# A change to a kernel

A Trainium2 kernel in raw Bass. Each change is traced through the code before it is run; then its result is given, and at the end why.

## The inputs

From the reference program:

~~~python
kernel_name = 'mk_early_fusion_d1_tok_img768_r4_755968'
~~~

The reference program's inputs, by name, type and shape:

~~~text
x: float32 [32, 64, 64, 3]
txt: float32 [32, 32, 192]
L0_tok_W: float32 [768, 192]
L0_tok_b: float32 [192]
L0_tok_pos_emb: float32 [16, 192]
L0_attn_Wq: float32 [192, 192]
L0_attn_bq: float32 [192]
L0_attn_Wk: float32 [192, 192]
L0_attn_bk: float32 [192]
L0_attn_Wv: float32 [192, 192]
L0_attn_bv: float32 [192]
L0_attn_Wo: float32 [192, 192]
L0_attn_bo: float32 [192]
L0_ffn_gate_w: float32 [8, 192]
L0_ffn_w13: float32 [8, 1024, 192]
L0_ffn_w2: float32 [8, 192, 512]
L0_ffn_norm_w: float32 [8, 192]
~~~

## The kernel

This version passes the check below. Parts that the changes do not touch are left out, as marked.

~~~python
from contextlib import ExitStack
import numpy as np
import concourse.bass as bass
from concourse import mybir
F32 = mybir.dt.float32
F32R = mybir.dt.float32r
BF16 = mybir.dt.bfloat16
U32 = mybir.dt.uint32
ALU = mybir.AluOpType
ACT = mybir.ActivationFunctionType
AX = mybir.AxisListType
P = 128
B, IMG, PATCH, CH = 32, 64, 16, 3
NPATCH = (IMG // PATCH) ** 2
PDIM = PATCH * PATCH * CH
PK = PDIM // P
NTXT = 32
S = NPATCH + NTXT
D = 192
D0, D1 = P, D - P
HEADS, HD = 12, 16
N = B * S
HALF = 64
GROUPS = 4
GT = 3
GP = 4
NT = GROUPS * GT
NPAIR = GROUPS * GP
GTOK = GT * P
E, H = 8, 512
# ... lines 31 to 46 stand in the diff
SMALL = SPARE0 + SPP
# ... lines 48 to 57 left out
        at = (np.arange(P) + i * P) % S
# ... lines 59 to 62 left out
    for lo in (0, HALF):
# ... lines 64 to 81 left out
def projected(j):
    i, g = j % GP, j // GP
    t = {2: GT * g, 3: GT * g + 1, 0: GT * g - 1}.get(i)
    return t if t is not None and 0 <= t < NT else None
def last_tile(j):
# ... lines 87 to 93 stand in the diff
        def sb(name, shape, dt=F32):
            return ctx.enter_context(nc.sbuf_tensor(name, shape, dt))
        def sem(name):
            return ctx.enter_context(nc.semaphore(name))
        idle_sb = sb("idle_sb", [P, 512], BF16)
        ident_sb = sb("ident_sb", [P, P])
        rope_sb = sb("rope_sb", [P, GT, 2, D])
        mask_sb = sb("mask_sb", [P, S])
        maskb_sb = sb("maskb_sb", [P, S], BF16)
        identb_sb = sb("identb_sb", [P, P], BF16)
        small_sb = sb("small_sb", [P, SMALL])
        orderf_sb = sb("orderf_sb", [P, P])
        before_sb = sb("before_sb", [P, P], BF16)
        every_sb = sb("every_sb", [P, P], BF16)
# ... lines 108 to 115 stand in the diff
        wv0_sb = sb("wv0_sb", [P, D])
        wv1_sb = sb("wv1_sb", [D1 + 1, D])
        wo0_sb = sb("wo0_sb", [P, D + E])
        wo1_sb = sb("wo1_sb", [D1 + 1, D + E])
        wot0_sb = sb("wot0_sb", [P, D + 1])
        wot1_sb = sb("wot1_sb", [D1, D + 1])
        gate_sb = sb("gate_sb", [P, 2, E])
        gatec_sb = sb("gatec_sb", [P, 2, E])
        early = sb("early", [P, PK * B * NPATCH])
        patch_sb = early[:, :].rearrange("p (k n) -> p k n", k=PK)
        rawa_sb = early[:, 0:2 * H]
        rawb_sb = early[:, 2 * H:4 * H]
        blank = sb("blank", [P, SPP * ROW])
        zero_sb = blank[:, :].rearrange("p (a r) -> p a r", r=ROW)
# ... lines 130 to 137 left out
        zs = keys[0:CR, 0:E * CC * ROW].rearrange("p (e c r) -> p e c r", e=E, c=CC)
        h_all = sb("h_all", [P, NT, D])
# ... lines 140 to 155 left out
        pr = sb("pr", [P, 2, HEADS, HALF])
        pT = sb("pT", [P, 2, HEADS // 2, P])
        rden = sb("rden", [P, HEADS])
        att = sb("att", [P, D])
# ... lines 160 to 168 stand in the diff
        top = sb("top", [P, NT, E])
        choice = sb("choice", [P, NT, E], U32)
        chosen = sb("chosen", [P, GT, 2])
        hot = sb("hot", [P, GT, 2, E])
        hots = sb("hots", [P, GT, E], BF16)
        count = sb("count", [P, E])
        pos = sb("pos", [P, GT, E])
        posk = sb("posk", [P, GT, 2, E])
        pk = sb("pk", [P, GT * 2])
        base = sb("base", [P, GT * 2])
        over = sb("over", [P, GT * 2])
        gapd = sb("gapd", [P, GT])
        ratio = sb("ratio", [P, GT])
        total = sb("total", [P, GT])
        wts = sb("wts", [P, GT, 2])
        wk = sb("wk", [P, GT, 2, E])
        slot = sb("slot", [P, NT * 2], U32)
        wah = sb("wah", [P, 2, 2 * H], F32R)
        wal = sb("wal", [P, 2, 2 * H], F32R)
        wbh = sb("wbh", [P, 2, 2 * H], F32R)
        wbl = sb("wbl", [P, 2, 2 * H], F32R)
# ... lines 190 to 196 left out
        sc = [ctx.enter_context(nc.psum_tensor(f"scores{i}", [P, 2, 512], F32)) for i in range(2)]
        b4 = ctx.enter_context(nc.psum_tensor("bank4", [P, 512], F32))
        b5 = ctx.enter_context(nc.psum_tensor("bank5", [P, 512], F32))
        b6 = ctx.enter_context(nc.psum_tensor("bank6", [P, 512], F32))
        b7 = ctx.enter_context(nc.psum_tensor("bank7", [P, 512], F32))
# ... lines 202 to 208 stand in the diff
        s_rope = [sem(f"rope_phase{i}_in") for i in range(GT)]
        s_mask = sem("mask_in"); s_order = sem("order_in")
        s_wv = [sem("wv0_in"), sem("wv1_in")]
        s_wo = [sem("wo0_in"), sem("wo1_in")]
        s_wot = [sem("wot0_in"), sem("wot1_in")]
        s_gatew = [sem("gate0_in"), sem("gate1_in")]
        s_ptok_in = sem("patch_tokens_placed")
# ... lines 216 to 224 stand in the diff
        s_xn = sem("xn_ready"); s_xt = sem("xn_turned"); s_xT = sem("xT_ready")
        s_qkp = sem("qk_product"); s_std = sem("std1_ready"); s_rot = sem("rope_parts")
# ... lines 227 to 229 left out
        s_sc = sem("scores"); s_mx = sem("maximum_ready"); s_sh = sem("scores_shifted"); s_exp = sem("exp_ready")
# ... lines 231 to 237 stand in the diff
        s_gap = sem("logit_gap"); s_ratio = sem("ratio_ready"); s_slot = sem("slot_ready")
        s_disp = sem("slots_written")
        s_raw = [sem("w13_in_even"), sem("w13_in_odd")]; s_w2 = [sem("w2_in_even"), sem("w2_in_odd")]
        s_nw = [sem(f"norm_w{i}_in") for i in range(3)]
        s_zs = [sem(f"rows_of_expert{e}_in") for e in range(E)]
        s_zn = sem("z_scaled"); s_zt = sem("z_turned"); s_zh = sem("z_high"); s_z = sem("z_ready")
        s_wh = sem("weights_high"); s_wl = sem("weights_rest")
        s_up = sem("up_product"); s_silu = sem("silu_ready"); s_hT = sem("hidden_ready")
        s_down = sem("down_product"); s_xw = sem("x_weighted"); s_yw = sem("y_weighted")
        s_tok = sem("token_index"); s_add = sem("added")
        block = ctx.enter_context(nc.Block())
# ... lines 249 to 261 stand in the diff
            sp.dma_start(wot0_sb[:, :], wot[0:P, :]).then_inc(s_wot[0], 16)
            sp.dma_start(wot1_sb[:, :], wot[P:D, :]).then_inc(s_wot[1], 16)
            sp.dma_start(wo0_sb[:, 0:D], wo[0:P, :]).then_inc(s_wo[0], 16)
# ... lines 265 to 278 left out
            def load_w13(e):
                at = s_raw[e % 2]
                sp.dma_start(rawa_sb, w13[e * D:e * D + P, :]).then_inc(at, 16)
                for lo in (0, D1):
                    sp.dma_start(rawb_sb[lo:lo + D1, :], w13[e * D + P:(e + 1) * D, :]).then_inc(at, 16)
            def load_w2(e):
                sp.dma_start(w2_sb[:, e % 2, :, :],
                             w2[e * H:(e + 1) * H, :].rearrange("(m p) d -> p m d", p=P)).then_inc(s_w2[e % 2], 16)
            load_w13(0)
            load_w2(0)
# ... lines 289 to 320 stand in the diff
                pe.transpose(bank[0:D1, P:2 * P], xn[:, D0:D], ident_sb[:, :]).then_inc(s_xt, 1)
# ... lines 322 to 398 left out
            def project(t):
                pe.wait_ge(s_oT, pairs_for(t))
                g, lo = (t // GT) % 2, (t % GT) * P
                pe.matmul(b6[:, 0:D + E], oT0[:, g, lo:lo + P], wo0_sb[:, :], start=True, stop=False)
# ... lines 403 to 408 stand in the diff
                        pe.matmul(bank[:, i * E:(i + 1) * E], every_sb[:, :], hots[:, q, :], start=(q == 0), stop=False)
                    pe.matmul(bank[:, i * E:(i + 1) * E], before_sb[:, :], hots[:, i, :], start=(i == 0), stop=True)
                for q in range(n):
# ... lines 412 to 430 stand in the diff
            pe.wait_ge(s_patch_rest, 16)
# ... lines 432 to 464 stand in the diff
                    v_product(j)
# ... lines 466 to 477 left out
                if i == 1:
                    v_product(j)
# ... lines 480 to 496 stand in the diff
                    pe.wait_ge(s_z, 2 * e)
                for n, bank in enumerate((b4, b5)):
                    for c in range(CC):
                        mm = pe.transpose(bank[:, c * CR:(c + 1) * CR], zn[:, c, n * P:(n + 1) * P],
                                          ident_sb[0:CR, 0:CR])
                    mm.then_inc(s_zt, 1)
            def expert(e):
# ... lines 504 to 543 left out
                else:
# ... lines 545 to 550 left out
                    pe.wait_ge(s_hT, MH * (e + 1))
                    for c in range(2):
# ... lines 553 to 575 stand in the diff
                act.copy(xT0[:, g, lo:lo + P], bank[:, 0:P])
                act.copy(xT1[0:D1, g, lo:lo + P], bank[0:D1, P:2 * P]).then_inc(s_xT, 1)
# ... lines 578 to 616 left out
            def weight(b):
# ... lines 618 to 625 stand in the diff
            for j in range(NPAIR + 1):
# ... lines 627 to 632 stand in the diff
                        act.wait_ge(s_wog, 1)
                        act.copy((wo0_sb, wo1_sb)[n][:, D:D + E], b6[0:w, n * E:(n + 1) * E]).then_inc(s_wogc, 1)
# ... lines 635 to 644 left out
                if i in (1, 2) and j < NPAIR:
# ... lines 646 to 659 stand in the diff
                if e >= 2:
                    act.wait_ge(s_up, MH * (e - 1))
# ... lines 662 to 674 stand in the diff
                    act.wait_ge(s_yw, CC * e)
                for c in range(CC):
                    ins = act.mul(xw[:, c, :], zs[:, e, c, 0:D], zs[:, e, c, W_COL + e:W_COL + e + 1])
# ... lines 678 to 685 stand in the diff
                    act.wait_ge(s_up, MH * e + m + 1)
                    if e >= 1 or m >= 2:
                        act.wait_ge(s_hT, MH * e + m - 1)
# ... lines 689 to 696 left out
        def _(dve):
# ... lines 698 to 702 left out
            dve.memset(vbd[:, :, :, :, :, :], 0.0).then_inc(s_pre, 1)
# ... lines 704 to 722 stand in the diff
                for t in tiles:
                    ins = dve.bn_stats(stats[:, t - lo, :], h_all[:, t, :])
                stat[0] += 1
                ins.then_inc(s_stat, 1)
                dve.wait_ge(s_stat, stat[0])
                for t in tiles:
                    ins = dve.bn_aggr(mv[:, t, :], stats[:, t - lo, :])
                stat[0] += 1
                ins.then_inc(s_stat, 1)
                dve.wait_ge(s_stat, stat[0])
                dve.tensor_scalar(ve1[:, lo:hi], mv[:, lo:hi, 1], LN_EPS, None, ALU.add).then_inc(s_var1, 1)
            def deviation(tiles, n):
                lo, hi = tiles[0], tiles[-1] + 1
                dve.wait_ge(s_rstd1, n + 1)
                dve.tensor_tensor(std1[:, lo:hi], ve1[:, lo:hi], rstd1[:, lo:hi], ALU.mult).then_inc(s_std, 1)
            def norm1(t):
                if t >= 1:
                    dve.wait_ge(s_xt, t)
                dve.tensor_scalar(xn[:, :], h_all[:, t, :], mv[:, t:t + 1, 0], rstd1[:, t:t + 1],
                                  ALU.subtract, ALU.mult).then_inc(s_xn, 1)
            def rotate(t):
# ... lines 744 to 759 left out
                for k in range(2):
                    ins = dve.tensor_tensor(rs4[:, :, :, k], pairs[:, :, :, 1 - k],
# ... lines 762 to 786 left out
            def link(ins):
# ... lines 788 to 815 stand in the diff
                    dve.wait_ge(s_slot, b)
                dve.wait_ge(s_choice, hi)
                link(dve.tensor_copy(chosen[:, 0:n, :], choice[:, lo:hi, 0:2]))
                ex = small_sb[:, EXP0:EXP0 + E].unsqueeze(1).to_broadcast([P, 2 * n, E])
                link(dve.tensor_tensor(hot[:, 0:n, :, :].rearrange("p a b e -> p (a b) e"), ex,
# ... lines 821 to 851 stand in the diff
                dve.tensor_tensor(h_all[:, t, :], sc[t // 2][:, t % 2, 0:D], h_all[:, t, :], ALU.add).then_inc(s_hin, 1)
                dve.wait_ge(s_hin, t + 1)
                statistics((t,), t)
# ... lines 855 to 881 stand in the diff
                if j < NPAIR:
                    shift(j)
                t = projected(j - 1)
                if t is not None:
# ... lines 886 to 918 stand in the diff
                    dve.wait_ge(s_zt, 2 * e)
                dve.tensor_copy(tok[:, e, :], zs[:, e, :, ID_COL]).then_inc(s_tok, 1)
                rms = zs[:, e, :, RMS_COL:RMS_COL + 1]
# ... lines 922 to 934 stand in the diff
                dve.scalar_tensor_tensor(z0l[:, par, :], b4[:, 0:CAP], nw0_sb[:, e:e + 1],
                                         z0h[:, par, :].bitcast(F32), ALU.mult, ALU.subtract).then_inc(s_z, 1)
                dve.wait_ge(s_zh, 2 * e + 2)
                low = z1[D1:P, par, :]
                dve.scalar_tensor_tensor(low, b5[D1:P, 0:CAP], nw1_sb[D1:P, e:e + 1],
                                         low.bitcast(F32), ALU.mult, ALU.subtract).then_inc(s_z, 1)
# ... lines 941 to 948 stand in the diff
                more = e + 1 < E
# ... lines 950 to 973 left out
        def _(pool):
            pool.memset(keys[:, 0:4 * 4 * GTOK], 0.0).then_inc(s_kzero, 1)
            def rstd(tiles, n):
                lo, hi = tiles[0], tiles[-1] + 1
                pool.wait_ge(s_var1, n + 1)
                pool.tensor_tensor(rstd1[:, lo:hi], ve1[:, lo:hi], small_sb[:, POW0:POW0 + hi - lo],
                                   ALU.pow).then_inc(s_rstd1, 1)
            def rotated(t):
                pool.wait_ge(s_rot, t + 1)
                if t >= 1:
                    pool.wait_ge(s_kt, t)
                pool.tensor_tensor(kk[:, 0:D], rc[:, D:2 * D], rs[:, D:2 * D], ALU.add)
                pool.tensor_tensor(kk[:, D:2 * P], rc[:, D + D0:2 * D], rs[:, D + D0:2 * D], ALU.add).then_inc(s_k, 1)
                if t >= 1:
                    pool.wait_ge(s_qt, t)
                def four(x):
                    return x[:, 0:P].rearrange("p (j par d) -> p par j d", par=2, d=HD)
                def two(x):
                    return x[:, P:D].rearrange("p (j par d) -> p par j d", par=2, d=HD)
                pool.tensor_tensor(qp[:, 0:288].rearrange("p (par x) -> p par x", x=144)[:, :, 0:P].rearrange(
                    "p par (j x) -> p par j x", x=32)[:, :, :, 0:HD], four(rc), four(rs), ALU.add)
                pool.tensor_tensor(qp[:, 256:416].rearrange("p (par x) -> p par x", x=80)[:, :, 0:64].rearrange(
# ... lines 996 to 1020 stand in the diff
            pool.wait_ge(s_ids, 1)
# ... lines 1022 to 1032 stand in the diff
                    pool.wait_ge(s_disp, 16)
# ... lines 1034 to 1036 left out
            for e in range(E):
# ... lines 1038 to 1040 left out
                for c in range(CC):
                    pool.wait_ge(s_yw, CC * e + c + 1)
                    pool.indirect_dma_start(
                        out=out, out_offset=bass.IndirectOffsetOnAxis(ap=tok[:, e, c:c + 1], axis=0),
# ... lines 1045 to 1051 stand in the diff
           L0_ffn_norm_w):
    import concourse.bacc as bacc
    from concourse.bass_utils import run_bass_kernel_spmd
    g = IMG // PATCH
# ... lines 1056 to 1067 stand in the diff
            np.concatenate([a["L0_attn_bq"], a["L0_attn_bk"], np.zeros(E, np.float32)])[None, :]], axis=0),
# ... lines 1069 to 1087 left out
~~~

## The check

Each version is built for the chip and then run in the instruction-level simulator with its race detector on. The run must end, and the outputs must be finite and agree with the reference within bounds. A version can fail by a data race, a semaphore race, a deadlock, NaN or inf, wrong values, a read of memory that it has not written, or a refusal by the build. The simulator fills memory that was never written with NaN and refuses most reads of bytes that still belong to an earlier tile.

## Change 1, to the kernel above

~~~diff
--- before.py
+++ after.py
@@ -31,16 +31,16 @@
 MH = H // P
 CAP = -(-5 * 2 * N // (4 * E))
 CC, CR = 4, CAP // 4
-ROW = D + E + 3
-W_COL, ID_COL, RSTD_COL, RMS_COL = D, D + E, D + E + 1, D + E + 2
+ROW = D + E + 2
+W_COL, ID_COL, RMS_COL = D, D + E, D + E + 1
 SPP = E * CAP // P
 FAR = 1.0e5
 LN_EPS, RMS_EPS = 1e-5, 1e-6
 assert CAP == 480 and N == 1536 and GTOK == 2 * S * GP
 ORDER = [0, 2, 4, 6, 1, 3, 5, 7, 8, 10, 9, 11]
 VCOLS = np.concatenate([np.arange(h * HD, (h + 1) * HD) for h in ORDER])
-SCATTERED = {5: (0,), 6: (1,), 7: (2,), 9: (3,), 10: (4,), 11: (5,), 13: (6, 7), 14: (8,), 16: (9, 10, 11)}
-BATCHES = [(0, 1, 2), (3, 4, 5), (6, 7, 8), (9, 10), (11,)]
+SCATTERED = {5: (0,), 6: (1,), 7: (2,), 9: (3,), 10: (4,), 11: (5,), 13: (6, 7), 14: (8,), 15: (9,), 16: (11,)}
+BATCHES = [(0, 1, 2), (3, 4, 5), (6, 7, 8), (9,), (10,), (11,)]
 EXP0, POW0 = 0, E
 IDS0 = POW0 + 3
 SPARE0 = IDS0 + NT
@@ -87,7 +87,7 @@
     return GT * (j // GP) + min(j % GP, GT - 1)
 def pairs_for(t):
     return GP * (t // GT) + t % GT + 2
-def build(nc, patches, hinit, posb, tokb, tokw, wqkg, wv, wo, wot, gate, w13, w2, normw,
+def build(nc, patches, hinit, posw, tokw, wqkg, wv, wo, wot, gate, w13, w2, normw,
           rope, mask, small, order, ident, out):
     slots = nc.dram_tensor("slots", (E * CAP, ROW), F32, kind="Internal").ap()
     with ExitStack() as ctx:
@@ -108,8 +108,7 @@
         place_sb = sb("place_sb", [P, GTOK])
         mean_sb = sb("mean_sb", [P, P])
         tokw_sb = sb("tokw_sb", [P, PK, D])
-        posb_sb = sb("posb_sb", [P, D])
-        tokb_sb = sb("tokb_sb", [P, D])
+        posw_sb = sb("posw_sb", [NPATCH + 1, D + P])
         ptok_sb = sb("ptok_sb", [P, GROUPS, D])
         wqkg0_sb = sb("wqkg0_sb", [P, 2 * D + E])
         wqkg1_sb = sb("wqkg1_sb", [D1 + 1, 2 * D + E])
@@ -160,9 +159,9 @@
         oT0 = sb("oT0", [P, 2, GTOK])
         oT1 = sb("oT1", [D1 + 1, 2, GTOK])
         st2 = sb("st2", [P, 6])
-        mv2 = sb("mv2", [P, 2])
+        mv2 = sb("mv2", [P, 2, 2])
         vp = sb("vp", [P, 2, 2])
-        iv = sb("iv", [P, 1])
+        pw = sb("pw", [P, NT, 2])
         rows = sb("rows", [P, NT, ROW])
         gx = sb("gx", [P, NT, E])
         lg = sb("lg", [P, NT, E])
@@ -202,7 +201,7 @@
         up_bank = [sc[0][:, 0, :], sc[0][:, 1, :], sc[1][:, 0, :], sc[1][:, 1, :]]
         s_idle = sem("idle_operand_ready")
         s_patch = sem("patches_in"); s_patch_rest = sem("other_patches_in")
-        s_tokw = sem("tokw_in"); s_posb = sem("posb_in"); s_tokb = sem("tokb_in")
+        s_tokw = sem("tokw_in"); s_posw = sem("posw_in")
         s_h0 = sem("first_text_in"); s_h = sem("other_text_in")
         s_ident = sem("ident_in"); s_small = sem("small_in")
         s_wqkg = [sem("wqkg0_in"), sem("wqkg1_in")]
@@ -216,9 +215,9 @@
         s_kzero = sem("keys_zeroed"); s_zeroed = sem("rows_zeroed"); s_zero = sem("zero_ready")
         s_ids = sem("ids_ready")
         s_h_out = sem("h_out")
-        s_pe_tok = sem("patch_product"); s_posum = sem("pos_bias_sum"); s_ptok = sem("patch_tokens_ready")
+        s_pe_tok = sem("patch_product"); s_ptok = sem("patch_tokens_ready")
         s_place = sem("place_ready"); s_placed = sem("first_patches_placed"); s_hin = sem("first_h_ready")
-        s_pre = sem("vector_pre_step"); s_ready = sem("buffers_ready"); s_maskb = sem("mask_bf16")
+        s_pre = sem("vector_pre_step"); s_ready = sem("buffers_ready"); s_maskb = sem("mask_bf16"); s_before = sem("order_bf16")
         s_gmean = sem("gate_mean"); s_gatec = sem("gate_centred"); s_wog = sem("output_gate_product")
         s_wogc = sem("output_gate_copied")
         s_stat = sem("statistics1"); s_var1 = sem("variance1_ready"); s_rstd1 = sem("rstd1_ready")
@@ -231,7 +230,7 @@
         s_pt = sem("probs_turned"); s_pT = sem("pT_ready")
         s_pv = sem("values_product"); s_den = sem("denominator"); s_att = sem("attention_ready")
         s_ot = sem("attention_turned"); s_oT = sem("oT_ready"); s_proj = sem("projection")
-        s_res = sem("residual_added"); s_lg = sem("logits_ready"); sC = sem("vector_step_C")
+        s_res = sem("residual_added"); s_lg = sem("logits_ready"); sC = sem("vector_step_C"); s_st2 = sem("statistics2"); s_diff = sem("logit_difference"); s_asg = sem("assign_step")
         s_vp2 = sem("variance2_ready"); s_pw = sem("rstd2_rms_ready"); s_row = sem("row_ready")
         s_top = sem("logits_sorted"); s_choice = sem("choice_ready")
         sR = sem("vector_step_R"); s_hots = sem("hots_ready"); s_pos = sem("positions"); s_posr = sem("positions_read")
@@ -249,13 +248,14 @@
         @block.sync
         def _(sp):
             sp.dma_start(patch_sb[:, :, 0:P], patches[:, :, 0:P]).then_inc(s_patch, 16)
-            sp.dma_start(tokw_sb[:, :, :], tokw).then_inc(s_tokw, 16)
+            sp.dma_start(posw_sb[:, :], posw).then_inc(s_posw, 16)
             sp.dma_start(wqkg0_sb[:, :], wqkg[0:P, :]).then_inc(s_wqkg[0], 16)
             sp.dma_start(wqkg1_sb[:, :], wqkg[P:D + 1, :]).then_inc(s_wqkg[1], 16)
             ro = rope.rearrange("p (i a d) -> p i a d", i=GT, a=2)
-            for i in range(GT):
+            for i in range(2):
                 sp.dma_start(rope_sb[:, i, :, :], ro[:, i, :, :]).then_inc(s_rope[i], 16)
             sp.dma_start(patch_sb[:, :, P:4 * P], patches[:, :, P:4 * P]).then_inc(s_patch_rest, 16)
+            sp.dma_start(rope_sb[:, 2, :, :], ro[:, 2, :, :]).then_inc(s_rope[2], 16)
             sp.dma_start(h_all[:, GT:NT, :], hinit[:, GT:NT, :]).then_inc(s_h, 16)
             sp.dma_start(wv0_sb[:, :], wv[0:P, :]).then_inc(s_wv[0], 16)
             sp.dma_start(wv1_sb[:, :], wv[P:D + 1, :]).then_inc(s_wv[1], 16)
@@ -289,32 +289,37 @@
             load_w2(1)
             ho = out[0:N, :].rearrange("(t p) d -> p t d", p=P)
             def residual(lo, hi):
-                sp.wait_ge(s_row, hi)
+                sp.wait_ge(s_row, 2 * hi)
                 sp.dma_start(ho[:, lo:hi, :], h_all[:, lo:hi, :]).then_inc(s_h_out, 16)
+            def load_rows(e):
+                sp.dma_start(zs[:, e, :, :],
+                             slots[e * CAP:(e + 1) * CAP, :].rearrange("(c p) r -> p c r", p=CR)).then_inc(s_zs[e], 16)
             residual(0, 6)
             residual(6, 9)
+            sp.wait_ge(s_wl, 2)
+            load_w13(1)
             sp.wait_ge(s_disp, 32 * NT + 16)
-            for e in range(E):
-                sp.dma_start(zs[:, e, :, :],
-                             slots[e * CAP:(e + 1) * CAP, :].rearrange("(c p) r -> p c r", p=CR)).then_inc(s_zs[e], 16)
-                if e == 0:
-                    residual(9, NT)
-            for e in range(1, E):
+            load_rows(0)
+            load_rows(1)
+            residual(9, NT)
+            load_rows(2)
+            for e in range(2, E):
                 sp.wait_ge(s_wl, 2 * e)
                 load_w13(e)
-                if e >= 2:
-                    sp.wait_ge(s_down, 2 * (e - 1))
-                    load_w2(e)
+                sp.wait_ge(s_down, 2 * (e - 1))
+                load_w2(e)
+                if e + 1 < E:
+                    load_rows(e + 1)
         @block.tensor
         def _(pe):
-            def stay_warm(n):
+            def stay_warm(n, bank):
                 for _ in range(n):
-                    pe.matmul(sc[0][:, 0, :], idle_sb[:, 0:P], idle_sb[:, :], start=True, stop=True)
+                    pe.matmul(bank[:, :], idle_sb[:, 0:P], idle_sb[:, :], start=True, stop=True)
             def patch_product(g, bank):
                 for k in range(PK):
-                    mm = pe.matmul(bank[:, 0:D], patch_sb[:, k, g * P:(g + 1) * P], tokw_sb[:, k, :],
-                                   start=(k == 0), stop=(k == PK - 1))
-                mm.then_inc(s_pe_tok, 1)
+                    pe.matmul(bank[:, 0:D], patch_sb[:, k, g * P:(g + 1) * P], tokw_sb[:, k, :],
+                              start=(k == 0), stop=False)
+                pe.matmul(bank[:, 0:D], posw_sb[:, D:D + P], posw_sb[:, 0:D], start=False, stop=True).then_inc(s_pe_tok, 1)
             def turn_x(t, bank):
                 pe.wait_ge(s_xn, t + 1)
                 pe.transpose(bank[:, 0:P], xn[:, 0:D0], ident_sb[:, :])
@@ -403,6 +408,8 @@
                 pe.matmul(b6[:, 0:D + E], oT1[:, g, lo:lo + P], wo1_sb[:, :], start=False, stop=True).then_inc(s_proj, 1)
             def positions(b, bank):
                 pe.wait_ge(s_hots, b + 1)
+                if b == 0:
+                    pe.wait_ge(s_before, 1)
                 n = len(BATCHES[b])
                 for i in range(n):
                     for q in range(i):
@@ -412,19 +419,21 @@
                     mm = pe.matmul(bank[:, n * E:(n + 1) * E], every_sb[:, :], hots[:, q, :], start=(q == 0), stop=(q == n - 1))
                 mm.then_inc(s_pos, 1)
             pe.wait_ge(s_idle, 1)
-            stay_warm(12)
+            stay_warm(10, b6)
             pe.wait_ge(s_patch, 16)
             pe.wait_ge(s_tokw, 16)
+            pe.wait_ge(s_posw, 16)
             patch_product(0, b7)
             pe.wait_ge(s_ptok, 1)
             pe.wait_ge(s_place, 1)
             for t in range(GT):
                 pe.matmul(sc[t // 2][:, t % 2, 0:D], place_sb[:, t * P:(t + 1) * P], ptok_sb[:, 0, :],
                           start=True, stop=True).then_inc(s_placed, 1)
-            pe.wait_ge(s_ident, 16)
+            stay_warm(5, b6)
             turn_x(0, b7)
             pe.wait_ge(s_wqkg[0], 16)
             pe.wait_ge(s_wqkg[1], 16)
+            stay_warm(2, b6)
             pe.wait_ge(s_ready, 1)
             qk_product(0)
             turn_x(1, b5)
@@ -432,33 +441,33 @@
             patch_product(1, sc[1][:, 1, :])
             turn_qk(0)
             qk_product(1)
-            patch_product(2, b6)
-            pe.wait_ge(s_hin, 3)
-            patch_product(3, sc[0][:, 0, :])
-            for n in range(2):
-                pe.wait_ge(s_gatew[n], 16)
-                pe.wait_ge(s_wot[n], 16)
-            pe.wait_ge(s_hin, 3)
-            pe.matmul(sc[0][:, 1, 0:E], mean_sb[:, :], gate_sb[:, 0, :], start=True, stop=False)
-            pe.matmul(sc[0][:, 1, 0:E], mean_sb[0:D1, :], gate_sb[0:D1, 1, :], start=False, stop=True).then_inc(s_gmean, 1)
-            for n in range(2):
-                pe.wait_ge(s_wv[n], 16)
+            def centre_gate():
+                for n in range(2):
+                    pe.wait_ge(s_gatew[n], 16)
+                pe.matmul(sc[1][:, 0, 0:E], mean_sb[:, :], gate_sb[:, 0, :], start=True, stop=False)
+                pe.matmul(sc[1][:, 0, 0:E], mean_sb[0:D1, :], gate_sb[0:D1, 1, :], start=False, stop=True).then_inc(s_gmean, 1)
+            def gate_behind_output():
+                for n in range(2):
+                    pe.wait_ge(s_wot[n], 16)
+                for n, (w, cols) in enumerate(((P, slice(0, P)), (D1 + 1, slice(P, D + 1)))):
+                    o = b6[0:w, n * E:(n + 1) * E]
+                    pe.matmul(o, wot0_sb[:, cols], gatec_sb[:, 0, :], start=True, stop=False)
+                    mm = pe.matmul(o, wot1_sb[:, cols], gatec_sb[0:D1, 1, :], start=False, stop=True)
+                mm.then_inc(s_wog, 1)
             pe.wait_ge(s_maskb, 1)
             for j in range(NPAIR + 1):
                 i = j % GP
                 xt, qk, qkt = front(j)
                 back = j >= 1
-                if j == 0:
+                if j == 1:
                     pe.wait_ge(s_ptok, GROUPS)
                     pe.wait_ge(s_gatec, 2)
                 if j < NPAIR:
                     scores(j)
+                if j == 0:
+                    patch_product(2, b6)
                 if j == 1:
-                    for n, (w, cols) in enumerate(((P, slice(0, P)), (D1 + 1, slice(P, D + 1)))):
-                        o = b6[0:w, n * E:(n + 1) * E]
-                        pe.matmul(o, wot0_sb[:, cols], gatec_sb[:, 0, :], start=True, stop=False)
-                        mm = pe.matmul(o, wot1_sb[:, cols], gatec_sb[0:D1, 1, :], start=False, stop=True)
-                    mm.then_inc(s_wog, 1)
+                    gate_behind_output()
                 if back:
                     turn_probs(j - 1)
                 if i == 2 and j < NPAIR:
@@ -480,17 +489,25 @@
                     if j >= GP:
                         pe.wait_ge(s_qT, GT * (j // GP + 1))
                         positions(j // GP - 1, b4)
-                if j == NPAIR:
-                    positions(3, b4)
+                if j >= NPAIR - 1:
+                    if j == NPAIR:
+                        pe.wait_ge(s_posr, 4)
+                    positions(j - 12, b4)
                 if back:
                     turn_attention(j - 1)
                 if i in (0, 3) and j < NPAIR:
+                    if j == 0:
+                        for n in range(2):
+                            pe.wait_ge(s_wv[n], 16)
                     v_product(j)
+                if j == 0:
+                    centre_gate()
+                    patch_product(3, sc[1][:, 1, :])
                 t = projected(j)
                 if t is not None:
                     project(t)
                 if j == NPAIR:
-                    positions(4, b5)
+                    positions(5, b5)
             def turn(e):
                 pe.wait_ge(s_zn, e + 1)
                 if e >= 1:
@@ -553,23 +570,25 @@
                         down(c, (3,), banks[c][0:CR, 0:D]).then_inc(s_down, 1)
                     for c in range(2, CC):
                         down(c, range(MH), banks[c][0:CR, 0:D]).then_inc(s_down, 1)
-            stay_warm(34)
+            stay_warm(28, up_bank[0])
             pe.wait_ge(s_disp, 32 * NT + 16)
-            stay_warm(20)
+            stay_warm(16, up_bank[0])
             turn(0)
             for e in range(E):
                 expert(e)
         @block.scalar
         def _(act):
+            act.dma_start(tokw_sb[:, :, :], tokw).then_inc(s_tokw, 16)
+            act.dma_start(ident_sb[:, :], ident).then_inc(s_ident, 16)
             act.dma_start(h_all[:, 0:GT, :], hinit[:, 0:GT, :]).then_inc(s_h0, 16)
-            act.dma_start(posb_sb[:, :], posb).then_inc(s_posb, 16)
-            act.dma_start(tokb_sb[:, :], tokb).then_inc(s_tokb, 16)
-            act.dma_start(ident_sb[:, :], ident).then_inc(s_ident, 16)
             act.dma_start(small_sb[:, :], small).then_inc(s_small, 16)
             act.dma_start(mask_sb[:, :], mask).then_inc(s_mask, 16)
-            act.dma_start(orderf_sb[:, :], order).then_inc(s_order, 16)
             act.dma_start(gate_sb[:, 0, :], gate[0:P, :]).then_inc(s_gatew[0], 16)
             act.dma_start(gate_sb[0:D1, 1, :], gate[P:D, :]).then_inc(s_gatew[1], 16)
+            act.dma_start(orderf_sb[:, :], order).then_inc(s_order, 16)
+            def patch_tokens(g, bank):
+                act.wait_ge(s_pe_tok, g + 1)
+                act.copy(ptok_sb[:, g, :], bank[:, 0:D]).then_inc(s_ptok, 1)
             def copy_x(t, bank):
                 g, lo = (t // GT) % 2, (t % GT) * P
                 act.wait_ge(s_xt, t + 1)
@@ -618,8 +637,21 @@
                 n = len(BATCHES[b])
                 act.wait_ge(s_gap, b + 1)
                 act.activation(ratio[:, 0:n], gapd[:, 0:n], ACT.Exp).then_inc(s_ratio, 1)
+            def split_high(e, n):
+                par = e % 2
+                if n == 0:
+                    act.wait_ge(s_raw[par], 48 * (e // 2 + 1))
+                if e >= 2 and n == 0:
+                    act.wait_ge(s_up, MH * (e - 1))
+                act.copy((wah, wbh)[n][:, par, :], (rawa_sb, rawb_sb)[n]).then_inc(s_wh, 1)
+            patch_tokens(0, b7)
+            act.wait_ge(s_ident, 16)
+            act.copy(identb_sb[:, :], ident_sb[:, :])
+            act.wait_ge(s_mask, 16)
+            act.copy(maskb_sb[:, :], mask_sb[:, :]).then_inc(s_maskb, 1)
             copy_x(0, b7)
             copy_x(1, b5)
+            patch_tokens(1, sc[1][:, 1, :])
             act.wait_ge(s_kzero, 1)
             copy_q(0)
             copy_k(0)
@@ -627,6 +659,8 @@
                 i = j % GP
                 xt, qk, qkt = front(j)
                 back = j >= 1
+                if j == 0:
+                    patch_tokens(2, b6)
                 if j == 1:
                     for n, w in enumerate((P, D1 + 1)):
                         act.wait_ge(s_wo[n], 16)
@@ -646,14 +680,20 @@
                     copy_v(j)
                 if i == 1 and j >= GP:
                     weight(j // GP - 1)
-                if j == NPAIR:
-                    weight(3)
+                if j >= NPAIR - 1:
+                    weight(j - 12)
                 if back:
                     copy_attention(j - 1)
                 if i in (0, 3) and j < NPAIR:
                     copy_v(j)
+                if j == 0:
+                    patch_tokens(3, sc[1][:, 1, :])
+                    act.wait_ge(s_order, 16)
+                    act.copy(before_sb[:, :], orderf_sb[:, :]).then_inc(s_before, 1)
+                if j in (12, 13):
+                    split_high(0, j - 12)
                 if j == NPAIR:
-                    weight(4)
+                    weight(5)
             def prepare(e):
                 par = e % 2
                 act.wait_ge(s_zt, 2 * e + 1)
@@ -662,13 +702,6 @@
                 act.mul(z0h[:, par, :], b4[:, 0:CAP], nw0_sb[:, e:e + 1]).then_inc(s_zh, 1)
                 act.wait_ge(s_zt, 2 * e + 2)
                 act.mul(z1[:, par, :], b5[:, 0:CAP], nw1_sb[:, e:e + 1]).then_inc(s_zh, 1)
-            def split_high(e, n):
-                par = e % 2
-                if n == 0:
-                    act.wait_ge(s_raw[par], 48 * (e // 2 + 1))
-                if e >= 2 and n == 0:
-                    act.wait_ge(s_up, MH * (e - 1))
-                act.copy((wah, wbh)[n][:, par, :], (rawa_sb, rawb_sb)[n]).then_inc(s_wh, 1)
             def weigh_x(e):
                 act.wait_ge(s_zs[e], 16)
                 if e >= 1:
@@ -678,8 +711,6 @@
                 ins.then_inc(s_xw, 1)
             for n in range(3):
                 act.wait_ge(s_nw[n], 16)
-            for n in range(2):
-                split_high(0, n)
             prepare(0)
             for e in range(E):
                 for m in range(MH):
@@ -704,19 +735,13 @@
             dve.memset(count[:, :], 0.0)
             dve.memset(mean_sb[:, :], 1.0 / D)
             dve.memset(every_sb[:, :], 1.0)
+            dve.memset(pr[:, :, :, :], 0.0).then_inc(s_ready, 1)
             dve.wait_ge(s_pre, 2)
             dve.memset(vbd[0:HALF, :, :, :, 0, HD:HD + 1], 1.0)
             dve.memset(vbd[HALF:P, :, :, :, 1, HD:HD + 1], 1.0)
             dve.wait_ge(s_ident, 16)
             dve.tensor_copy(place_sb[:, :].rearrange("p (b s) -> p b s", s=S)[:, :, 0:NPATCH],
                             ident_sb[:, :].rearrange("p (b s) -> p b s", s=NPATCH)).then_inc(s_place, 1)
-            dve.wait_ge(s_posb, 16)
-            dve.wait_ge(s_tokb, 16)
-            dve.tensor_tensor(posb_sb[:, :], posb_sb[:, :], tokb_sb[:, :], ALU.add).then_inc(s_posum, 1)
-            dve.wait_ge(s_posum, 1)
-            def patch_tokens(g, bank):
-                dve.wait_ge(s_pe_tok, g + 1)
-                dve.tensor_tensor(ptok_sb[:, g, :], bank[:, 0:D], posb_sb[:, :], ALU.add).then_inc(s_ptok, 1)
             stat = [0]
             def statistics(tiles, n):
                 lo, hi = tiles[0], tiles[-1] + 1
@@ -788,28 +813,40 @@
                 steps[0] += 1
                 ins.then_inc(sC, 1)
                 dve.wait_ge(sC, steps[0])
+            def split_rest(e, n):
+                par = e % 2
+                dve.wait_ge(s_wh, 2 * e + n + 1)
+                if n == 0:
+                    dve.tensor_tensor(wal[:, par, :], rawa_sb, wah[:, par, :].bitcast(F32), ALU.subtract).then_inc(s_wl, 1)
+                else:
+                    dve.tensor_tensor(wbl[:, par, :], rawb_sb, wbh[:, par, :].bitcast(F32), ALU.subtract).then_inc(s_wl, 1)
             def residual(t):
                 dve.wait_ge(s_proj, t + 1)
                 ht = h_all[:, t, :]
                 dve.tensor_tensor(ht, b6[:, 0:D], ht, ALU.add).then_inc(s_res, 1)
                 dve.tensor_tensor(lg[:, t, :], b6[:, D:D + E], gx[:, t, :], ALU.add).then_inc(s_lg, 1)
                 dve.wait_ge(s_res, t + 1)
-                link(dve.bn_stats(st2[:, :], ht))
-                link(dve.bn_aggr(mv2[:, :], st2[:, :]))
+                dve.bn_stats(st2[:, :], ht).then_inc(s_st2, 1)
+                dve.wait_ge(s_lg, t + 1)
+                dve.max(top[:, t, :], lg[:, t, :]).then_inc(s_top, 1)
+                dve.wait_ge(s_st2, 2 * t + 1)
+                dve.bn_aggr(mv2[:, t % 2, :], st2[:, :]).then_inc(s_st2, 1)
+                dve.wait_ge(s_top, t + 1)
+                dve.max_index(choice[:, t, :], top[:, t, :], lg[:, t, :]).then_inc(s_choice, 1)
+                dve.wait_ge(s_st2, 2 * t + 2)
+                v = mv2[:, t % 2, 1:2]
                 if t >= 2:
                     dve.wait_ge(s_pw, t - 1)
-                link(dve.tensor_scalar(vp[:, t % 2, 0:1], mv2[:, 1:2], LN_EPS, None, ALU.add))
-                link(dve.reciprocal(iv[:, :], vp[:, t % 2, 0:1]))
-                dve.tensor_scalar(vp[:, t % 2, 1:2], iv[:, :], mv2[:, 1:2], RMS_EPS / 4, ALU.mult, ALU.add).then_inc(s_vp2, 1)
-                dve.wait_ge(s_lg, t + 1)
-                dve.max(top[:, t, :], lg[:, t, :]).then_inc(s_top, 1)
+                dve.tensor_scalar(vp[:, t % 2, 0:1], v, LN_EPS, None, ALU.add)
+                dve.tensor_scalar(vp[:, t % 2, 1:2], v, 1.0 + RMS_EPS / 4, LN_EPS * RMS_EPS / 4,
+                                  ALU.mult, ALU.add).then_inc(s_vp2, 1)
             def norm2(t):
-                dve.wait_ge(s_top, t + 1)
-                dve.max_index(choice[:, t, :], top[:, t, :], lg[:, t, :]).then_inc(s_choice, 1)
                 dve.wait_ge(s_pw, t + 1)
-                dve.tensor_scalar(rows[:, t, 0:D], h_all[:, t, :], mv2[:, 0:1], rows[:, t, RSTD_COL:RSTD_COL + 1],
+                dve.tensor_scalar(rows[:, t, 0:D], h_all[:, t, :], mv2[:, t % 2, 0:1], pw[:, t, 0:1],
                                   ALU.subtract, ALU.mult).then_inc(s_row, 1)
-            def route(b):
+                dve.scalar_tensor_tensor(rows[:, t, RMS_COL:RMS_COL + 1], pw[:, t, 1:2], vp[:, t % 2, 0:1], pw[:, t, 0:1],
+                                         ALU.mult, ALU.mult).then_inc(s_row, 1)
+            def pick(b):
                 tiles = BATCHES[b]
                 n, lo, hi = len(tiles), tiles[0], tiles[-1] + 1
                 if b >= 1:
@@ -821,31 +858,53 @@
                                        chosen[:, 0:n, :].rearrange("p a b -> p (a b)").unsqueeze(2).to_broadcast([P, 2 * n, E]),
                                        ALU.is_equal))
                 dve.tensor_tensor(hots[:, 0:n, :], hot[:, 0:n, 0, :], hot[:, 0:n, 1, :], ALU.add).then_inc(s_hots, 1)
-                link(dve.tensor_tensor(gapd[:, 0:n], top[:, lo:hi, 1], top[:, lo:hi, 0], ALU.subtract))
-                dve.tensor_tensor(gapd[:, 0:n], gapd[:, 0:n], rows[:, lo:hi, RSTD_COL], ALU.mult).then_inc(s_gap, 1)
+                dve.tensor_tensor(gapd[:, 0:n], top[:, lo:hi, 1], top[:, lo:hi, 0], ALU.subtract).then_inc(s_diff, 1)
+            def scale_gap(b):
+                tiles = BATCHES[b]
+                n, lo, hi = len(tiles), tiles[0], tiles[-1] + 1
+                dve.wait_ge(s_diff, b + 1)
+                dve.wait_ge(s_pw, hi)
+                dve.tensor_tensor(gapd[:, 0:n], gapd[:, 0:n], pw[:, lo:hi, 0], ALU.mult).then_inc(s_gap, 1)
+            def route(b):
+                pick(b)
+                scale_gap(b)
             def assign(b, bank):
                 tiles = BATCHES[b]
                 n, lo, hi = len(tiles), tiles[0], tiles[-1] + 1
                 dve.wait_ge(s_pos, b + 1)
-                link(dve.tensor_tensor(pos[:, 0:n, :], bank[:, 0:n * E].rearrange("p (a e) -> p a e", e=E),
-                                       count[:, :].unsqueeze(1).to_broadcast([P, n, E]), ALU.add))
-                dve.tensor_tensor(count[:, :], bank[:, n * E:(n + 1) * E], count[:, :], ALU.add).then_inc(s_posr, 1)
-                link(dve.tensor_tensor(posk[:, 0:n, :, :], hot[:, 0:n, :, :],
-                                       pos[:, 0:n, :].unsqueeze(2).to_broadcast([P, n, 2, E]), ALU.mult))
-                link(dve.tensor_reduce(pk[:, 0:2 * n], posk[:, 0:n, :, :].rearrange("p a b e -> p (a b) e"), AX.X, ALU.add))
+                dve.tensor_tensor(pos[:, 0:n, :], bank[:, 0:n * E].rearrange("p (a e) -> p a e", e=E),
+                                  count[:, :].unsqueeze(1).to_broadcast([P, n, E]), ALU.add).then_inc(s_asg, 1)
+                dve.wait_ge(s_ratio, b + 1)
+                dve.tensor_scalar(total[:, 0:n], ratio[:, 0:n], 1.0, None, ALU.add).then_inc(s_asg, 1)
+                at = 8 * b
+                dve.wait_ge(s_asg, at + 1)
+                dve.tensor_tensor(posk[:, 0:n, :, :], hot[:, 0:n, :, :],
+                                  pos[:, 0:n, :].unsqueeze(2).to_broadcast([P, n, 2, E]), ALU.mult).then_inc(s_asg, 1)
+                dve.wait_ge(s_asg, at + 2)
+                dve.reciprocal(wts[:, 0:n, 0], total[:, 0:n]).then_inc(s_asg, 1)
+                dve.wait_ge(s_asg, at + 3)
+                dve.tensor_reduce(pk[:, 0:2 * n], posk[:, 0:n, :, :].rearrange("p a b e -> p (a b) e"), AX.X,
+                                  ALU.add).then_inc(s_asg, 1)
+                dve.wait_ge(s_asg, at + 4)
+                dve.tensor_tensor(wts[:, 0:n, 1], wts[:, 0:n, 0], ratio[:, 0:n], ALU.mult).then_inc(s_asg, 1)
+                dve.wait_ge(s_asg, at + 5)
                 dve.scalar_tensor_tensor(base[:, 0:2 * n], chosen[:, 0:n, :].rearrange("p a b -> p (a b)"), float(CAP),
                                          pk[:, 0:2 * n], ALU.mult, ALU.add)
-                link(dve.tensor_scalar(over[:, 0:2 * n], pk[:, 0:2 * n], float(CAP), FAR, ALU.is_ge, ALU.mult))
+                dve.tensor_scalar(over[:, 0:2 * n], pk[:, 0:2 * n], float(CAP), FAR, ALU.is_ge, ALU.mult).then_inc(s_asg, 1)
+                dve.wait_ge(s_asg, at + 6)
+                dve.tensor_tensor(wk[:, 0:n, :, :], hot[:, 0:n, :, :],
+                                  wts[:, 0:n, :].unsqueeze(3).to_broadcast([P, n, 2, E]), ALU.mult).then_inc(s_asg, 1)
+                dve.wait_ge(s_asg, at + 7)
                 dve.tensor_tensor(slot[:, 2 * lo:2 * hi], over[:, 0:2 * n], base[:, 0:2 * n], ALU.add)
-                dve.wait_ge(s_ratio, b + 1)
-                link(dve.tensor_scalar(total[:, 0:n], ratio[:, 0:n], 1.0, None, ALU.add))
-                link(dve.reciprocal(wts[:, 0:n, 0], total[:, 0:n]))
-                link(dve.tensor_tensor(wts[:, 0:n, 1], wts[:, 0:n, 0], ratio[:, 0:n], ALU.mult))
-                link(dve.tensor_tensor(wk[:, 0:n, :, :], hot[:, 0:n, :, :],
-                                       wts[:, 0:n, :].unsqueeze(3).to_broadcast([P, n, 2, E]), ALU.mult))
+                dve.wait_ge(s_asg, at + 8)
                 dve.tensor_tensor(rows[:, lo:hi, W_COL:W_COL + E], wk[:, 0:n, 0, :], wk[:, 0:n, 1, :],
                                   ALU.add).then_inc(s_slot, 1)
-            patch_tokens(0, b7)
+                dve.tensor_tensor(count[:, :], bank[:, n * E:(n + 1) * E], count[:, :], ALU.add).then_inc(s_posr, 1)
+            def route_last(t, b, bank):
+                pick(b)
+                scale_gap(b)
+                norm2(t)
+                assign(b, bank)
             dve.wait_ge(s_h0, 16)
             for t in range(GT):
                 dve.wait_ge(s_placed, t + 1)
@@ -855,27 +914,12 @@
                 if t == 1:
                     dve.wait_ge(s_rstd1, 1)
                     norm1(0)
-            dve.memset(pr[:, :, :, :], 0.0).then_inc(s_ready, 1)
             for t in range(GT):
                 deviation((t,), t)
-            dve.wait_ge(s_std, GT)
             norm1(1)
             rotate(0)
-            patch_tokens(1, sc[1][:, 1, :])
-            dve.wait_ge(s_mask, 16)
-            dve.wait_ge(s_ident, 16)
-            dve.tensor_copy(maskb_sb[:, :], mask_sb[:, :])
-            dve.tensor_copy(identb_sb[:, :], ident_sb[:, :]).then_inc(s_maskb, 1)
-            patch_tokens(2, b6)
+            norm1(2)
             rotate(1)
-            patch_tokens(3, sc[0][:, 0, :])
-            norm1(2)
-            dve.wait_ge(s_gmean, 1)
-            for n in range(2):
-                w = (P, D1)[n]
-                dve.tensor_tensor(gatec_sb[0:w, n, :], gate_sb[0:w, n, :], sc[0][0:w, 1, 0:E], ALU.subtract).then_inc(s_gatec, 1)
-            dve.wait_ge(s_order, 16)
-            dve.tensor_copy(before_sb[:, :], orderf_sb[:, :])
             for j in range(NPAIR + 1):
                 i, g = j % GP, j // GP
                 xt, qk, qkt = front(j)
@@ -886,33 +930,39 @@
                     norm2(t)
                 if i == 1 and j >= GP:
                     route(g - 1)
-                if j == NPAIR:
-                    route(3)
-                if i == 1 and g + 1 < GROUPS:
-                    if g == 0:
-                        dve.wait_ge(s_ptok_in, 16 * (GTOK // S))
-                    statistics(range(GT * (g + 1), GT * (g + 2)), GT + g)
-                    deviation(range(GT * (g + 1), GT * (g + 2)), GT + g)
+                if j >= NPAIR - 1:
+                    route(j - 12)
+                if 2 <= j <= GROUPS:
+                    deviation(range(GT * (j - 1), GT * j), GT + j - 2)
                 if j >= 1:
                     divide(j - 1)
+                if 1 <= j < GROUPS:
+                    if j == 1:
+                        dve.wait_ge(s_ptok_in, 16 * (GTOK // S))
+                    statistics(range(GT * j, GT * (j + 1)), GT + j - 1)
                 nxt = front(j + 1)[0]
                 if nxt is not None:
                     if nxt % GT == 0:
-                        dve.wait_ge(s_std, GT + nxt // GT)
+                        dve.wait_ge(s_rstd1, GT + nxt // GT)
                     norm1(nxt)
                 if i == 1 and j >= GP:
                     assign(g - 1, b4)
-                if j == NPAIR:
-                    assign(3, b4)
+                if j >= NPAIR - 1:
+                    assign(j - 12, b4)
                 if qk is not None:
                     rotate(qk)
+                if j == 0:
+                    dve.wait_ge(s_gmean, 1)
+                    for n in range(2):
+                        w = (P, D1)[n]
+                        dve.tensor_tensor(gatec_sb[0:w, n, :], gate_sb[0:w, n, :], sc[1][0:w, 0, 0:E], ALU.subtract).then_inc(s_gatec, 1)
                 t = projected(j)
                 if t is not None:
                     residual(t)
+                if j in (13, 14):
+                    split_rest(0, j - 13)
                 if j == NPAIR:
-                    norm2(t)
-                    route(4)
-                    assign(4, b5)
+                    route_last(NT - 1, 5, b5)
             def scale(e):
                 dve.wait_ge(s_zs[e], 16)
                 if e >= 1:
@@ -922,13 +972,6 @@
                 dve.tensor_tensor(zn[:, :, 0:D], zs[:, e, :, 0:D], rms.to_broadcast([CR, CC, D]), ALU.mult)
                 dve.tensor_tensor(zn[:, :, D:2 * P], zs[:, e, :, D0:D], rms.to_broadcast([CR, CC, D1]),
                                   ALU.mult).then_inc(s_zn, 1)
-            def split_rest(e, n):
-                par = e % 2
-                dve.wait_ge(s_wh, 2 * e + n + 1)
-                if n == 0:
-                    dve.tensor_tensor(wal[:, par, :], rawa_sb, wah[:, par, :].bitcast(F32), ALU.subtract).then_inc(s_wl, 1)
-                else:
-                    dve.tensor_tensor(wbl[:, par, :], rawb_sb, wbh[:, par, :].bitcast(F32), ALU.subtract).then_inc(s_wl, 1)
             def z_rest(e):
                 par = e % 2
                 dve.wait_ge(s_zh, 2 * e + 1)
@@ -941,8 +984,6 @@
             def weigh(e, c, o):
                 dve.scalar_tensor_tensor(yw[:, c, :], o, zs[:, e, c, W_COL + e:W_COL + e + 1], xw[:, c, :],
                                          ALU.mult, ALU.add).then_inc(s_yw, 1)
-            for n in range(2):
-                split_rest(0, n)
             scale(0)
             z_rest(0)
             for e in range(E):
@@ -996,25 +1037,26 @@
                     "p par (j x) -> p par j x", x=32)[:, :, :, 0:HD], two(rc), two(rs), ALU.add).then_inc(s_q, 1)
             def power2(t):
                 pool.wait_ge(s_vp2, t + 1)
-                pool.tensor_tensor(rows[:, t, RSTD_COL:RSTD_COL + 2], vp[:, t % 2, :], small_sb[:, POW0:POW0 + 2],
+                pool.tensor_tensor(pw[:, t, :], vp[:, t % 2, :], small_sb[:, POW0:POW0 + 2],
                                    ALU.pow).then_inc(s_pw, 1)
             def scatter(t):
                 pool.wait_ge(s_slot, [t in tiles for tiles in BATCHES].index(True) + 1)
-                pool.wait_ge(s_row, t + 1)
+                pool.wait_ge(s_row, 2 * (t + 1))
                 for k in range(2):
                     pool.indirect_dma_start(
                         out=slots, out_offset=bass.IndirectOffsetOnAxis(ap=slot[:, 2 * t + k:2 * t + k + 1], axis=0),
                         in_=rows[:, t, :], in_offset=None,
                         bounds_check=E * CAP - 1, oob_is_err=False).then_inc(s_disp, 16)
+            pool.memset(zero_sb[:, 0:SPP // 2, :], 0.0).then_inc(s_zeroed, 1)
             pool.wait_ge(s_small, 16)
             for t in range(GT):
                 rstd((t,), t)
             pool.tensor_copy(rows[:, :, ID_COL], small_sb[:, IDS0:IDS0 + NT]).then_inc(s_ids, 1)
             rotated(0)
-            pool.memset(zero_sb, 0.0).then_inc(s_zeroed, 1)
-            pool.wait_ge(s_zeroed, 1)
+            pool.memset(zero_sb[:, SPP // 2:, :], 0.0).then_inc(s_zeroed, 1)
+            rotated(1)
+            pool.wait_ge(s_zeroed, 2)
             pool.tensor_copy(zero_sb[:, :, ID_COL], small_sb[:, SPARE0:SPARE0 + SPP]).then_inc(s_zero, 1)
-            rotated(1)
             pool.wait_ge(s_zero, 1)
             pool.wait_ge(s_ptok_in, 16 * (GTOK // S))
             pool.dma_start(slots.rearrange("(p r) c -> p r c", p=P), zero_sb).then_inc(s_disp, 16)
@@ -1022,11 +1064,13 @@
             for j in range(NPAIR + 1):
                 i, g = j % GP, j // GP
                 xt, qk, qkt = front(j)
-                if i == 1 and g + 1 < GROUPS:
-                    rstd(range(GT * (g + 1), GT * (g + 2)), GT + g)
                 if qk is not None:
                     rotated(qk)
+                if 1 <= j < GROUPS:
+                    rstd(range(GT * j, GT * (j + 1)), GT + j - 1)
                 t = projected(j)
+                if j == NPAIR:
+                    scatter(NT - 2)
                 if t is not None:
                     power2(t)
                 if j == GP + 1:
@@ -1045,7 +1089,7 @@
                         in_=yw[:, c, :], in_offset=None,
                         bounds_check=N + CAP - 1, oob_is_err=True, compute_op=ALU.add).then_inc(s_add, 16)
             pool.wait_ge(s_add, 64 * E)
-_INS = ["patches", "hinit", "posb", "tokb", "tokw", "wqkg", "wv", "wo", "wot", "gate", "w13", "w2", "normw",
+_INS = ["patches", "hinit", "posw", "tokw", "wqkg", "wv", "wo", "wot", "gate", "w13", "w2", "normw",
         "rope", "mask", "small", "order", "ident"]
 def kernel(x, txt, L0_tok_W, L0_tok_b, L0_tok_pos_emb, L0_attn_Wq, L0_attn_bq, L0_attn_Wk, L0_attn_bk,
            L0_attn_Wv, L0_attn_bv, L0_attn_Wo, L0_attn_bo, L0_ffn_gate_w, L0_ffn_w13, L0_ffn_w2,
@@ -1056,12 +1100,12 @@
     a = {k: np.asarray(v) for k, v in locals().copy().items() if isinstance(v, np.ndarray) or hasattr(v, "dtype")}
     flat = a["x"].reshape(B, g, PATCH, g, PATCH, CH).transpose(2, 4, 5, 0, 1, 3).reshape(PK, P, B * NPATCH)
     hinit = np.concatenate([np.zeros((B, NPATCH, D), np.float32), a["txt"]], axis=1)
+    pattern = np.concatenate([np.tile(np.eye(NPATCH, dtype=np.float32), (1, P // NPATCH)), np.ones((1, P), np.float32)], axis=0)
     wo = np.concatenate([a["L0_attn_Wo"][VCOLS], a["L0_attn_bo"][None, :]], axis=0)
     arrays = {
         "patches": flat.transpose(1, 0, 2),
         "hinit": hinit.reshape(NT, P, D).transpose(1, 0, 2),
-        "posb": np.tile(a["L0_tok_pos_emb"], (P // NPATCH, 1)),
-        "tokb": np.tile(a["L0_tok_b"][None, :], (P, 1)),
+        "posw": np.concatenate([np.concatenate([a["L0_tok_pos_emb"], a["L0_tok_b"][None, :]], axis=0), pattern], axis=1),
         "tokw": a["L0_tok_W"].reshape(PK, P, D).transpose(1, 0, 2),
         "wqkg": np.concatenate([
             np.concatenate([a["L0_attn_Wq"], a["L0_attn_Wk"], a["L0_ffn_gate_w"].T], axis=1),
~~~

### Trace

1. Hunks, in order.
- Constants: ROW 203 to 202, RSTD_COL dropped, tail batches (9,), (10,), (11,), SCATTERED[15] and [16].
- Inputs: posb and tokb become posw_sb [17, 320]. mv2 is doubled; pw [P, NT, 2] replaces iv.
- Semaphores: s_posw, s_before, s_st2, s_diff and s_asg appear; s_posum, s_posb and s_tokb go.
- Sync: rope phase 2 and load_w13(1) move, load_rows is staggered, s_row counts double.
- Tensor: warm-up to b6, bias by matmul, patch products 2 and 3 inside j=0 (b6, sc[1] plane 1), gate mean to sc[1] plane 0.
- Scalar: patch token copies, bf16 casts, early split_high(0).
- Vector: s_ready earlier, s_std waits removed, deviation moved, residual and assign rewritten.
- Pool: zeroing halved, rstd after rotated, scatter(10) at j=16.

2. Bias matmul. lhsT is posw_sb[:, D:D+P] = [17, 128], rhs is [17, 192], output [128, 192], inside one bank. The pattern gives column p a one at row p mod 16 and a one in row 16, so the product is pos_emb[p mod 16] + tok_b. The chain opens with `start=(k == 0)` and ends with `stop=True`. PE waits s_posw before the first product. `_INS`, `build` and the arrays agree on the name, and the shapes fit.

3. Removed `pe.wait_ge(s_ident, 16)`. PE still waits s_place, which Vector raises after its own s_ident wait, so ident is covered. identb and maskb are written by Scalar in order; the second raises s_maskb, on which PE waits. s_ready now precedes the ones written in vbd, but s_place follows them and PE waits it first. These close.

4. sc[1] and b6 in j=0. Is sc[1] plane 1 still being read for group 1 when patch_product(3) writes it? Scalar runs patch_tokens(1) before copy_q(0) and copy_k(0), and scores(0) needs those turned operands, though its wait is unprinted. Plane 0 held placed tile 2; Vector reads it before norm1(1), and turn_x(1) waits `s_xn` 2. At j=1 PE waits `s_ptok` 4 and `s_gatec` 2 before scores(1), which covers both planes. gate_behind_output reuses b6 after that same s_ptok wait.

5. Deadlock in j=0. Pool blocks on s_ptok_in, which needs ptok 3, made late in PE's j=0. Does j=0 need Pool's loop? The prelude does rotated(0) and rotated(1) before the block. PE's prelude turns qk 0, so the first loop turn should be tile 1, already served. The body of front is left out; the prelude and the s_qT wait at j=4g+1 agree with tile 2's product at j=0 and its turn at j=1.

6. Pool's swap of rstd and rotated. At j=1 Vector raises s_var1 to 4 in statistics, then norm1(3) waits `s_rstd1` 4, before rotate(qk). A tile to rotate at j=1 would lock Pool. With the pattern of step 5, tile 3's product falls at j=2 and j=1 has none. Pool's rstd(3..5, 3) waits s_var1 4 and proceeds. Groups 2 and 3 are computed at j=2 and 3, well before use.

7. Second norm. With v the variance, vp0 = v + L and vp1 = v(1+R/4) + LR/4 = v + (R/4)(v+L). pw is each to the power -1/2. RMS is pw1·vp0·pw0 = sqrt(vp0/vp1), equal to (v/(v+L) + R/4)^-1/2, the old value. residual(t) raises s_st2 to 2t+1 and 2t+2, as waited. vp slot t%2 is protected from Pool by `s_pw` t-1 and from norm2(t) by residual(t+2)'s waits on its own `s_res` and `s_st2` increments, since norm2(t) is issued before residual(t+2).

8. assign. Increments per batch: pos 1, total 2, posk 3, reciprocal 4, reduce 5, second weight 6, over 7, wk 8; `at = 8 * b` matches. Slot waits at+7, rows wait at+8. count is written after s_slot rises; is the next read ordered? pick(b)'s hots is issued later on the same in-order queue, raises s_hots, PE answers s_pos, and assign(b) waits it. The same chain stops positions from overwriting b4 early; positions(4) also waits s_posr 4.

9. Tail. Tile 9 is projected at j=14, 10 at 15, 11 at 16. At j=15 route(3) waits s_choice 10 and s_pw 10, both from j=14. At j=16 Pool runs scatter(10), needing s_slot 5 and s_row 22, before power2(11). Vector's norm2(10), route(4) and assign(4) do not need power2(11), so Pool gets through. route_last then finds s_pw 12, and PE's positions(5) uses b5. Every tile is scattered once, so s_disp reaches 32·12+16.

10. Sync and experts. load_w13(1) waits s_wl 2, after both readers of raw. Expert 0's splits run at j=12 to 14 with s_wh 1 and 2 before s_wl. load_rows(e+1) waits s_wl 2e and s_down 2(e-1), two experts back, so no consumer feeds its own load. Zeroing raises s_zeroed twice and Pool waits 2; SPP is 30, split 15 and 15.

11. std1. The prelude's `dve.wait_ge(s_std, GT)` is gone, and norm1 now waits s_rstd1. For group 1, deviation at j=2 is followed by statistics with s_stat waits before rotate(3), which orders std1 for Vector. For rotate(0) no printed wait follows deviation. The Trainium skill's Vector page says a same-engine read after write needs a semaphore. Whether rotate reads std1, or waits s_std itself, stands in left-out lines, so no fault can be shown.

12. Weighing. No printed count, bank or operand fails. The riskiest new access is patch_product(3) into sc[1] before scores(1), closed by `pe.wait_ge(s_ptok, GROUPS)`. The remaining doubt is std1 in rotate(0), which would be a data race. The forecast is a pass.

Verdict before the run: it passes the check (chance of passing: 66 in 100).

### Result

The version passed the check. It also gave the right result on a Trainium2 chip.

## Why change 1 passed

A near version read memory that it had not written, or went out of bounds:

~~~text
RuntimeError: Attempt to read data for sbuf tensor rows (id: 61) accessed memory that's partially uninitialized
~~~

From that version to this one:

~~~diff
--- before.py
+++ after.py
@@ -32,6 +32,6 @@
 CAP = -(-5 * 2 * N // (4 * E))
 CC, CR = 4, CAP // 4
-ROW = D + E + 3
-W_COL, ID_COL, RSTD_COL, RMS_COL = D, D + E, D + E + 1, D + E + 2
+ROW = D + E + 2
+W_COL, ID_COL, RMS_COL = D, D + E, D + E + 1
 SPP = E * CAP // P
 FAR = 1.0e5
~~~

Each row is scattered whole: `in_=rows[:, t, :]` reads all ROW columns, so each one needs a writer. The change makes Pool's `power2` write `pw[:, t, :]`, where it had written `rows[:, t, RSTD_COL:RSTD_COL + 2]`. The reciprocal deviation thus no longer lands in `rows`.

With `ROW = D + E + 2`, a row has 202 columns. `norm2` writes 0 to 191 and column 201 (`RMS_COL`). `assign` writes 192 to 199 under `W_COL`, and the `ID_COL` copy writes 200. Nothing is left over. `scatter` waits `s_slot` and `pool.wait_ge(s_row, 2 * (t + 1))`, where the second increment belongs to the RMS write.

The near version differs only in keeping `ROW = D + E + 3` and `RSTD_COL`. Its rows had 203 columns, and column 201 had no writer left. The message names `rows` as "partially uninitialized"; the reader is likely the scatter, since the message names no instruction. Before the change, `power2` filled that column itself.

The rule, that such a read of unwritten bytes is refused, comes from the check and the message. On a chip the near version is not run; no printed line reads the stale column back for a result.

The trace in hindsight. The forecast was right, but the place where the near version broke was never tested. Step 1 noted "ROW 203 to 202" and step 9 counted the scatters, yet no step matched the columns of `rows[:, t, :]` to their writers; step 7 followed `pw` only for its value.

Step 11 is false in "For rotate(0) no printed wait follows deviation": `norm1(1)` stands between them and runs `dve.wait_ge(s_xt, t)` with t = 1, though that does not wait on `s_std`.

Steps 4, 5, 6 and 11 leaned on left-out lines, of `scores` in step 4 and of `front` or `rotate` in the others. The pass settles the deadlock doubts and, in the simulator, the `std1` race.

To carry over. When a change moves a value out of a record that is later copied whole, list every column of the record with its writer, and check that the record's width shrank with the removed write.
